# A change to a kernel

A Trainium2 kernel in raw Bass. Each change is traced through the code before it is run; then its result is given, and at the end why.

## The inputs

From the reference program:

~~~python
kernel_name = 'mk_gnn_ffn_d1_gnn_r16_c94e8f'
~~~

The reference program's inputs, by name, type and shape:

~~~text
x: float32 [3125, 768]
src: int32 [50000]
dst: int32 [50000]
L0_gnn_W1: float32 [768, 768]
L0_gnn_a_src1: float32 [8, 96]
L0_gnn_a_dst1: float32 [8, 96]
L0_gnn_b1: float32 [768]
L0_gnn_W2: float32 [768, 768]
L0_gnn_a_src2: float32 [1, 768]
L0_gnn_a_dst2: float32 [1, 768]
L0_gnn_b2: float32 [768]
L0_ffn_router_w: float32 [8, 768]
L0_ffn_probe_w: float32 [24, 768]
L0_ffn_router_emb: float32 [8, 24]
L0_ffn_fatigue: float32 [8]
L0_ffn_energy: float32 [8]
L0_ffn_w_fast1: float32 [8, 768, 192]
L0_ffn_w_slow1: float32 [8, 768, 192]
L0_ffn_h_fast1: float32 [8, 768, 192]
L0_ffn_m_gate1: float32 [8]
L0_ffn_b1: float32 [8, 192]
L0_ffn_w_fast2: float32 [8, 192, 768]
L0_ffn_w_slow2: float32 [8, 192, 768]
L0_ffn_h_fast2: float32 [8, 192, 768]
L0_ffn_m_gate2: float32 [8]
L0_ffn_b2: float32 [8, 768]
~~~

## The kernel

This version passes the check below. Parts that the changes do not touch are left out, as marked.

~~~python
import concourse.bass as bass
from concourse import mybir
from contextlib import ExitStack
P = 128
N, C, E = 3125, 768, 50000
NB = -(-N // P)
NP = NB * P
KC = C // P
NT = 392
EP = NT * P
RING = 14
UN = 14
BATCH = 7
# ... lines 14 to 21 left out
LOOKS = 3
PER = PICKS // LOOKS
GATHERS = UN - PICKS
GT = 8
# ... lines 26 to 34 stand in the diff
QUOTA = 3
ROW_GROUPS = ((0, 4), (4, 4), (8, 4), (12, 4), (16, 4), (20, 2), (22, 2), (24, 1))
LO = 2 * GPB
GPB1 = 3
LO1 = 2 * GPB1
LOOK_BLOCKS1 = GROUPS // GPB1
US = 7
# ... lines 42 to 46 left out
ROW = 776
# ... lines 48 to 51 left out
NE, HID, DR = 8, 192, 24
# ... lines 53 to 55 left out
LATE = UNITS - EARLY
# ... lines 57 to 73 left out
class Steps:
    def __init__(self, eng, sem):
        self.eng, self.sem, self.base, self.n = eng, sem, 0, 0
    def step(self, ins, hold=None):
        self.n += 1
        ins.then_inc(self.sem, 1)
        self.eng.wait_ge(self.sem, self.base + self.n)
        if hold:
            self.eng.sem_inc(hold, 1)
    def loop(self, turn, n):
        self.start, self.size = self.base + self.n, n
        self.base, self.n = turn * n + self.start, 0
    def done(self, turns):
        assert self.n == self.size, (self.n, self.size)
        self.base, self.n = self.start + turns * self.size, 0
def gnn_ffn(nc, io, out):
    with ExitStack() as ctx:
        def sb(name, shape, dt=f32):
            return ctx.enter_context(nc.sbuf_tensor(name, shape, dt))
        part_sems, parts_run = [], [0]
        ids = sorted(nc.free_semaphores)
        def sem(name):
            half = len(ids) // 2
            assert len(part_sems) < half
            part_sems.append(nc.alloc_semaphore(name=name, num=ids[parts_run[0] % 2 * half + len(part_sems)]))
            return part_sems[-1]
        def run(part, *args):
            part(*args)
# ... lines 102 to 119 left out
        ring = sb("ring", [P, 7 * ROW])
# ... lines 121 to 124 left out
        def part(n, of=work):
# ... lines 126 to 128 left out
        raw = [part(ROW) for _ in range(2)]
        xn = [part(C) for _ in range(2)]
        tmp = [part(C) for _ in range(2)]
        xT = [part(C).rearrange("p (k n) -> p k n", k=KC) for _ in range(2)]
# ... lines 133 to 142 left out
        msg_rows = ([ring[:, k * ROW:(k + 1) * ROW] for k in range(7)] + [agg_part(ROW) for _ in range(4)]
# ... lines 144 to 165 left out
        carry = sb("carry", [P, 3, 8])
# ... lines 167 to 175 left out
        mps = ctx.enter_context(nc.psum_tensor("mps", [P, 2, 512], f32))
        narrow = [mps[:, sl % 2, sl // 2 * P:(sl // 2 + 1) * P] for sl in range(SB)]
        bank_user = (1, 3, 2, 2, 2)
        def blocks(eng, body, st=None, steps=0, first=0, last=NB):
            n = (last - first) // 2
            with eng.Fori(0, n) as i:
                if st:
                    st.loop(i, 2 * steps)
                body(i * 2 + first, first % 2, i + first // 2)
                body(i * 2 + (first + 1), (first + 1) % 2, i + (first + 1) // 2)
            if st:
                st.done(n)
            if (last - first) % 2:
                body(last - 1, (last - 1) % 2, (last - 1) // 2)
        def fives(eng, body, st=None, steps=0):
# ... lines 191 to 196 left out
        def pipelined(eng, stages, st=None, steps=0):
            deepest, turns = max(lag for _, lag in stages), NB // SB
            assert turns * SB == NB
            def place(turn, j):
                for fn, lag in stages:
                    back, sl = divmod(j - lag, SB)
                    if isinstance(turn, int) and not 0 <= turn * SB + j - lag < NB:
                        continue
                    fn((turn + back) * SB + sl, sl, turn + back)
            for j in range(SB):
                place(0, j)
            with eng.Fori(1, turns) as i:
                if st:
                    st.loop(i - 1, steps * SB)
                for j in range(SB):
                    place(i, j)
# ... lines 213 to 221 left out
        def setup():
            misc, made = sem("setup_in"), sem("setup_pool")
            with nc.Block() as block:
# ... lines 225 to 230 left out
                def _(pool):
# ... lines 232 to 237 left out
                    nc.gpsimd.affine_select(out=ident[:, :], in_=ident[:, :], compare_op=ALU.not_equal, fill=1.0,
                                            base=0, pattern=[[-1, P]], channel_multiplier=1)
        def features():
            H = HEADS[0]
            L = "_f0"
# ... lines 243 to 253 left out
                def spot(n):
                    at[0] += n
                    assert at[0] <= of.shape[1], (at[0], of.shape)
                    return of[:, at[0] - n:at[0]]
# ... lines 258 to 260 left out
            a_vec, wa_tmp = [spot(C) for _ in range(2)], spot(C)
# ... lines 262 to 271 left out
            pcol, before, win_dst, ends = spot_w(1), spot_w(1), spot_w(1), spot_w(2)
# ... lines 273 to 286 left out
            with nc.Block() as block:
                @block.sync
                def _(sp):
# ... lines 290 to 299 left out
                    for place, off in ((prev, 0), (cur, 1), (nxt, 2)):
                        sp.dma_start(place, flat[off:off + EP].rearrange("(p t) -> p t", p=P)).then_inc(dst_in, 16)
# ... lines 302 to 323 left out
                def _(pool):
                    st = Steps(pool, chain_p)
                    st.step(nc.gpsimd.memset(tri, 1.0))
                    nc.gpsimd.affine_select(out=tri, in_=tri, compare_op=ALU.is_gt, fill=0.0, base=0,
                                            pattern=[[1, P]], channel_multiplier=-1).then_inc(made, 1)
# ... lines 329 to 342 left out
                def _(dve):
# ... lines 344 to 366 left out
                    def openings():
# ... lines 368 to 385 left out
                        dve.sem_inc(open_set, 1)
# ... lines 387 to 419 left out
                    for b in range(NB):
# ... lines 421 to 423 left out
                        if b == 0:
                            dve.wait_ge(hist_ps, 1)
                            st.step(V.tensor_copy(small[:, 0, :], index_ps[:, 0:NB]))
                            dve.sem_inc(cnt_ready, 1)
# ... lines 428 to 435 left out
                        if b == KC // 2:
                            dve.sem_inc(wa_done, 1)
# ... lines 438 to 451 left out
                        if b == 14:
# ... lines 453 to 455 left out
                            dve.sem_inc(open_set, 1)
# ... lines 457 to 466 left out
                def _(pe):
# ... lines 468 to 475 left out
                    def node_scores(g, k):
                        first, n = ROW_GROUPS[g]
                        if k == 0:
                            pe.wait_ge(h_ready, first + n)
# ... lines 480 to 485 left out
                    def scores_back(g):
                        pe.wait_ge(lT_ready, g + 1)
                        first, n = ROW_GROUPS[g]
# ... lines 489 to 522 left out
                def _(act):
# ... lines 524 to 527 left out
                    def normalised(b):
# ... lines 529 to 531 left out
                        nc.scalar.activation(xn[b % 3], rows[b % RB], ACT.Identity, bias=shift[b % 3], scale=st2[b % 3][:, 1:2]
# ... lines 533 to 537 left out
                    def scores_out(g):
                        act.wait_ge(lT_ps, g + 1)
                        first, n = ROW_GROUPS[g]
                        nc.scalar.activation(scores_T[:, first * P:(first + n) * P], places[g % 2][:, 0:n * P], ACT.Copy).then_inc(lT_ready, 1)
# ... lines 542 to 555 left out
        def features_next():
            H = HEADS[0]
            L = "_f1"
# ... lines 559 to 561 left out
            rows = [ring[:, j * ROW:(j + 1) * ROW] for j in range(RB)]
            y = [work[:, j * C:(j + 1) * C] for j in range(3)]
            low = [edges[:, j * C:(j + 1) * C] for j in range(3)]
            bias = edges[:, 3 * C:4 * C]
            scores_T = edges[0:2, 4 * C:4 * C + NP]
            banks = [tps, acc[:, 0:2, :], acc[:, 2:4, :]]
            places = [mps[0:2, j, 0:P] for j in range(2)]
# ... lines 569 to 571 left out
            first = 4 * C + NP
            unit = [edges[:, first + j * C:first + (j + 1) * C] for j in range(EARLY)]
            scales = edges[:, first + EARLY * C:first + EARLY * C + 4 * EARLY]
            def part(name, j):
                return io[name][j:j + 1, :, :].rearrange("a p n -> (a p) n")
            with nc.Block() as block:
                @block.sync
                def _(sp):
# ... lines 580 to 582 left out
                    sp.dma_start(bias, io["b1g"].partition_broadcast(P)).then_inc(b_in, 16)
# ... lines 584 to 587 left out
                    for b in range(RB, NB):
                        sp.wait_ge(y_ready, b - RB + 1)
                        load(b)
                        if b - RB < EARLY:
                            sp.dma_start(unit[b - RB], part("w_slow", b - RB)).then_inc(unit_in[b - RB], 16)
# ... lines 593 to 599 left out
                def _(pool):
                    for j in range(EARLY + 1):
                        if j < EARLY:
                            pool.wait_ge(scaled, j + 1)
                            pool.dma_start(unit[j], part("w_hebb", j), accum_op=ALU.add).then_inc(unit_hebb[j], 16)
                        if j > 0:
                            pool.wait_ge(unit_hebb[j - 1], 16)
                            pool.dma_start(unit[j - 1], part("w_fast", j - 1), accum_op=ALU.add).then_inc(unit_fast[j - 1], 16)
                @block.vector
                def _(dve):
                    st = Steps(dve, chain_v)
                    V = nc.vector
                    def quotients(b):
# ... lines 613 to 619 left out
                        for h in range(H):
                            cols = slice(h * (C // H), (h + 1) * (C // H))
                            ins = V.scalar_tensor_tensor(y[b % 3][:, cols], row[:, h, 0:HC - 1], z[:, h:h + 1], bias[:, cols],
# ... lines 623 to 638 left out
                def _(pe):
# ... lines 640 to 662 left out
                    for b in range(NB):
                        m = nc.tensor.transpose(mps[:, 0, b * 16:b * 16 + 2], scores_T[:, b * P:(b + 1) * P], ident[0:2, 0:2])
                    m.then_inc(al_ps, 1)
                @block.scalar
                def _(act):
                    def negatives(b):
# ... lines 669 to 671 left out
                        nc.scalar.activation(low[b % 3].rearrange("p (a n) -> p a n", a=2), banks[b % 3][:, :, 0:3 * P],
                                             ACT.Relu, scale=-1.0).then_inc(neg_ready, 1)
                    def exps(b):
                        act.wait_ge(neg_ready, b + 1)
                        nc.scalar.activation(low[b % 3], low[b % 3], ACT.Exp, scale=-1.0).then_inc(exp_ready, 1)
# ... lines 677 to 679 left out
                    def scale(j):
                        act.wait_ge(unit_in[j], 16)
                        for a in range(4):
                            quarter = unit[j][:, a * (C // 4):(a + 1) * (C // 4)]
                            ins = nc.scalar.activation(quarter, quarter, ACT.Copy, scale=scales[:, j * 4 + a:j * 4 + a + 1])
                        ins.then_inc(scaled, 1)
                    act.wait_ge(scale_in, 16)
                    for b in range(NB):
# ... lines 688 to 691 left out
                        if 0 <= b - 5 < EARLY:
                            scale(b - 5)
# ... lines 694 to 696 left out
                    nc.scalar.activation(al_node[:, :, 0:2], mps[:, 0, 0:NB * 16].rearrange("p (b h) -> p b h", b=NB)[:, :, 0:2],
# ... lines 698 to 700 left out
        def products_scores_first():
            H = HEADS[0]
            L = "_p"
            slot_ready, mm_done, row_ready, tick_a, tick_v, chain_v = (
                sem(n + L) for n in ("slot_ready", "mm_done", "row_ready", "tick_a", "tick_v", "dve"))
            st_out = [sem(f"st_out{h}" + L) for h in range(2)]
            col_set, ones_set, pick_ready, look_ps, look_used, vec_in = (
# ... lines 708 to 713 stand in the diff
            src_s, first_s, top, dst_s = (values(j, H) for j in range(4))
            peak = ex = first_s
            EW = NT * 8
            at = [2 * EW]
            def spot(n):
                at[0] += n
                assert at[0] <= 3 * EW
# ... lines 721 to 730 stand in the diff
            heads = [r.rearrange("p (h c) -> p h c", h=H) for r in raw]
# ... lines 732 to 738 stand in the diff
                    for b in range(NB):
                        pool.indirect_dma_start(first_val[0], bass.IndirectOffsetOnAxis(ap=first_idx[:, b:b + 1], axis=0),
                                                al_node[:, b, H:2 * H], None, bounds_check=EP - 1,
                                                oob_is_err=False).then_inc(first_st, 16)
                    for t in range(LOOKED, NT):
                        n = t - LOOKED
                        if n % PACE == 0:
                            pool.wait_ge(look_ps, max(1, n * FIRST_GROUPS // (NT - LOOKED) - 2))
# ... lines 747 to 749 left out
                def _(sp):
                    def low_bits(G, g):
                        sp.dma_start(lo_b[g], lo_rows[G * (GF * P):(G + 1) * (GF * P)].partition_broadcast(P)).then_inc(lo_in[g], 16)
# ... lines 753 to 756 left out
                    for g in range(LO):
# ... lines 758 to 762 left out
                    for G in range(LO, FIRST_GROUPS):
                        sp.wait_ge(pick_ready, G - LO + 1)
                        low_bits(G, G % LO)
                        if G % LO == LO - 1 and 2 <= G // LO + 1 < KC:
                            chunk(G // LO + 1)
                        if G == FIRST_GROUPS // 2:
                            sp.wait_ge(first_st, 16 * NB)
                            sp.dma_start(first_s, first_val[0].rearrange("(p t) h -> p t h", p=P)).then_inc(first_in, 16)
                    sp.wait_ge(ex_ready, 1)
                    sp.dma_start(edge_ex[0].rearrange("(p t) h -> p t h", p=P), src_s).then_inc(ex_st, 16)
                    sp.wait_ge(ex_st, 16)
# ... lines 774 to 786 stand in the diff
                        for k in range(KC):
                            before(k)
                            if k == 0:
                                pe.wait_ge(slot_ready, b + 1)
                                pe.wait_ge(row_ready, b + 1)
                            for c in range(2):
                                m = nc.tensor.matmul(acc[:, sl * 2 + c, 0:C // 2], xT[sl][:, k, :], wg[:, k, c * (C // 2):(c + 1) * (C // 2)],
# ... lines 794 to 802 stand in the diff
                    def carry_back(n, place):
                        pe.wait_ge(row_done, n + 1)
                        src = row_scan[0:H, place, 1:P + 1] if place == 1 else row_scan[0:H, place, 0:P]
                        nc.tensor.transpose(mps[:, 1, 0:H], src, ident[0:H, 0:H]).then_inc(carry_ps, 1)
                    def weights_out(h):
# ... lines 808 to 810 left out
                            pe.wait_ge(exT_ready, h - 1)
                        for c in range(4):
                            m = nc.tensor.transpose(tps[:, h % 2, c * R:(c + 1) * R],
                                                    rows[0:R, c, :].rearrange("r (q h) -> r q h", h=H)[:, :, h], ident[0:R, 0:R])
# ... lines 815 to 821 stand in the diff
                             (FB + 1, 1): lambda: carry_back(1, 0),
                             (FB + 3, 1): lambda: carry_out(2, top[:, 0, :]),
                             (FB + 3, 2): lambda: carry_back(2, 1),
                             (NB - 1, 0): lambda: weights_out(0),
# ... lines 826 to 832 left out
                    for b in range(LOOK_BLOCKS, NB):
                        products(b, b % 2, late_lookups(b) if LOOK_BLOCKS + 2 <= b < FB else before_chunk(b))
# ... lines 835 to 837 left out
                def _(act):
                    act.sem_inc(mm_done, 2)
                    act.sem_inc(row_ready, 2)
                    act.wait_ge(ones_set, 2)
                    for sl in range(2):
                        act.sem_inc(st_out[sl], 16)
                    def slot(b, sl):
                        act.wait_ge(mm_done, b + 1)
                        act.sem_inc(tick_a, 1)
# ... lines 847 to 852 left out
                                                       acc[:, sl * 2 + c, 0:C // 2].rearrange("p (h c) -> p h c", h=H // 2), ACT.Copy)
                        ins.then_inc(row_ready, 1)
                        act.wait_ge(row_ready, b + 3)
                        act.dma_start(feat_tab[0][b * P:(b + 1) * P, :], raw[sl]).then_inc(st_out[sl], 16)
# ... lines 857 to 866 stand in the diff
                        body(b, b % 2, b // 2)
                        if b == FB + 5:
                            act.wait_ge(d_ready, 1)
# ... lines 870 to 875 left out
                def _(dve):
                    st = Steps(dve, chain_v)
                    V = nc.vector
                    dve.sem_inc(look_used, 2)
                    scores = al_node[:, :, 0:H].rearrange("p b h -> p h b")
                    rest_v = rest.rearrange("p (h b) -> p h b", h=H)
                    parts = [table[:, c, :].rearrange("p (h b) -> p h b", h=H) for c in range(3)]
                    st.step(V.tensor_copy(parts[0], scores))
                    st.step(V.tensor_tensor(rest_v, scores, parts[0], ALU.subtract))
                    st.step(V.tensor_copy(parts[1], rest_v))
                    st.step(V.tensor_tensor(rest_v, rest_v, parts[1], ALU.subtract))
# ... lines 887 to 897 stand in the diff
                        dve.wait_ge(look_ps, G + 1)
                        dve.sem_inc(tick_v, 1)
                        for a in range(2):
                            ins = V.tensor_tensor(prod[:, a * 2 * W:(a + 1) * 2 * W].rearrange("p (t h n) -> p t h n", t=2, h=H),
                                                  look[j][:, a, 0:2 * W].rearrange("p (t h n) -> p t h n", t=2, h=H),
                                                  mask[:, a * 2:(a + 1) * 2, :].unsqueeze(2).to_broadcast([P, 2, H, NB]), ALU.mult)
                        st.step(ins)
                        dve.sem_inc(look_used, 1)
                        st.step(V.tensor_reduce(edges[:, ds(G * (GF * H), GF * H)], prod.rearrange("p (t n) -> p t n", n=NB), AX, ALU.add))
                    def next_attention(k, s, n):
                        dve.wait_ge(chunk_in[s], n * 16 + 16)
                        dve.sem_inc(tick_v, 1)
# ... lines 910 to 922 stand in the diff
                    def scan(out, x, reset, init, ops, back):
                        for h in range(H):
                            o, r, v = out[:, :, h], reset[:, :], x[:, :, h]
# ... lines 926 to 929 left out
                    def whole_scan(n, place, out, x, reset, ops, back, init):
                        scan(out, x, reset, init, ops, back)
                        dve.sem_inc(last_ready, 1)
                        dve.wait_ge(row_ps, n + 1)
                        o = row_scan[0:H, place, 0:P] if back else row_scan[0:H, place, 1:P + 1]
                        r, v = row_rst[0:H, place, :], mps[0:H, 0, 0:P]
                        if back:
                            o, r, v = o[:, ::-1], r[:, ::-1], v[:, ::-1]
                        V.tensor_tensor_scan(o, r, v, init, *ops).then_inc(row_done, 1)
                        dve.wait_ge(carry_ps, n + 1)
                        st.step(V.tensor_copy(carry[:, place, 0:H], mps[:, 1, 0:H]))
                        scan(out, x, reset, carry[:, place, :], ops, back)
                    held, most = (ALU.mult, ALU.add), (ALU.add, ALU.max)
# ... lines 943 to 950 stand in the diff
                    whole_scan(2, 1, top, peak, rst_b, most, True, NEG)
                    st.step(V.tensor_tensor(src_s, src_s, dst_s, ALU.add))
                    st.step(V.tensor_tensor(top, top, dst_s, ALU.add))
# ... lines 954 to 956 left out
        def products_scores():
            L = "_q"
            slot_ready, mm_done, row_ready = (sem(n + L) for n in ("slot_ready", "mm_done", "row_ready"))
            tick_a, tick_v, tick_p, chain_v = (sem(n + L) for n in ("tick_a", "tick_v", "tick_p", "dve"))
            st_out = [sem(f"st_out{h}" + L) for h in range(2)]
            col_set, scale_in, pick_ready, look_ps, look_used = (
                sem(n + L) for n in ("col_set", "scale_in", "pick", "look_ps", "look_used"))
            lo_in = [sem(f"lo_in{g}" + L) for g in range(LO1)]
# ... lines 965 to 972 left out
            def spot(n):
                at[0] += n
                assert at[0] <= edges.shape[1]
                return edges[:, at[0] - n:at[0]]
            def spot_r(n):
                at_r[0] += n
                assert at_r[0] <= ring.shape[1]
                return ring[:, at_r[0] - n:at_r[0]]
            ex = spot(NT)
            src_s, peak_s, top, first_s, dst_s, hi_s = (spot(NT) for _ in range(6))
            mask = spot(GT * NB).rearrange("p (t n) -> p t n", t=GT)
            prod = spot(3 * GT * NB)
            pick = [spot(GT * P // 2).bitcast(bf16) for _ in range(2)]
            table = spot(3 * NB // 2 + 1).bitcast(bf16)[:, 0:3 * NB]
            rest, pcol, scales = spot(NB), spot(1), spot(4 * LATE)
            unit = [spot(C) for _ in range(US)]
            lo_b = [spot_r(GT * P // 2).bitcast(bf16) for _ in range(LO1)]
# ... lines 990 to 992 left out
            look = (tps, mps)
            with nc.Block() as block:
                @block.gpsimd
                def _(pool):
                    nc.gpsimd.iota(pcol, pattern=[[0, 1]], base=0, channel_multiplier=1,
                                   allow_small_or_imprecise_dtypes=True).then_inc(col_set, 1)
# ... lines 999 to 1004 left out
                    def part(name, j):
                        return io[name][EARLY + j:EARLY + j + 1, :, :].rearrange("a p n -> (a p) n")
                    for j in range(LATE + 1):
                        if j < LATE:
                            pool.wait_ge(scaled, j + 1)
                            pool.dma_start(unit[j % US], part("w_hebb", j), accum_op=ALU.add).then_inc(unit_hebb[j % US], 16)
                        if j > 0:
                            pool.wait_ge(unit_hebb[(j - 1) % US], (j - 1) // US * 16 + 16)
                            pool.dma_start(unit[(j - 1) % US], part("w_fast", j - 1), accum_op=ALU.add).then_inc(unit_fast[(j - 1) % US], 16)
# ... lines 1014 to 1018 left out
                def _(sp):
                    def low_bits(G, g):
                        sp.dma_start(lo_b[g], lo_rows[ds(G * (GT * P), GT * P)].partition_broadcast(P)).then_inc(lo_in[g], 16)
# ... lines 1022 to 1036 left out
                    for G in range(GROUPS - LO1):
                        sp.wait_ge(pick_ready, G + 1)
                        sp.dma_start(lo_b[G % LO1], lo_rows[(G + LO1) * (GT * P):(G + LO1 + 1) * (GT * P)].partition_broadcast(P)
                                     ).then_inc(lo_in[G % LO1], 16)
                        if G % 2 == 1 and loaded < US:
                            load(loaded)
                            loaded += 1
                        if G == SCAN_AT:
                            sp.wait_ge(first_st, 16 * NB)
                            sp.dma_start(first_s, first_val[1].rearrange("(p t) h -> p (t h)", p=P)).then_inc(first_in, 16)
                        if G >= SCAN_AT and (G - SCAN_AT) * LATE >= (stored + 1) * GPB1 * NB:
# ... lines 1048 to 1067 left out
                def _(pe):
                    def lookup(G, j):
                        pe.wait_ge(pick_ready, G + 1)
                        pe.wait_ge(look_used, G + 1)
                        for c in range(GT):
                            m = nc.tensor.matmul(look[j][:, c // 4, (c % 4) * 3 * NB:(c % 4 + 1) * 3 * NB],
                                                 pick[j][:, c * P:(c + 1) * P], table, start=True, stop=True)
                        m.then_inc(look_ps, 1)
                    def products(b, sl, before):
                        for k in range(KC):
                            before(k)
                            if k == 0:
                                pe.wait_ge(slot_ready, b + 1)
                                pe.wait_ge(row_ready, b + 1)
                            for c in range(2):
                                m = nc.tensor.matmul(acc[:, sl * 2 + c, 0:C // 2], xT[sl][:, k, :], wg[:, k, c * (C // 2):(c + 1) * (C // 2)],
                                                     start=(k == 0), stop=(k == KC - 1))
                        m.then_inc(mm_done, 1)
                    turn_of = {1: 0, 3: 1, 5: 2}
                    assert len(turn_of) == GPB1
                    with pe.Fori(0, LOOK_BLOCKS1 // 2) as i:
                        for j in range(2):
                            products(i * 2 + j, j, lambda k: lookup(i * LO1 + (j * GPB1 + turn_of[k]), (j * GPB1 + turn_of[k]) % 2) if k in turn_of else None)
                    lookup(GROUPS - 1, 0)
                    def carry_out(n, col):
                        pe.wait_ge(last_ready, n + 1)
                        nc.tensor.transpose(mps[0:1, 0, 0:P], col, ident[:, :]).then_inc(row_ps, 1)
                    def carry_back(n, place):
                        pe.wait_ge(row_done, n + 1)
                        src = row_scan[0:1, place, 1:P + 1] if place == 1 else row_scan[0:1, place, 0:P]
                        nc.tensor.transpose(mps[:, 1, 0:1], src, ident[0:1, 0:1]).then_inc(carry_ps, 1)
# ... lines 1099 to 1116 left out
                    for b in range(LOOK_BLOCKS1, LOOK_BLOCKS1 + 7):
                        products(b, b % 2, before_chunk(b))
                    first = LOOK_BLOCKS1 + 7
                    assert first % 2 == 1 and (NB - first) % 2 == 0
                    with pe.Fori(0, (NB - first) // 2) as i:
                        for j in range(2):
                            products(i * 2 + (first + j), (first + j) % 2, lambda k: None)
                @block.scalar
                def _(act):
                    act.sem_inc(mm_done, 2)
                    act.sem_inc(row_ready, 2)
                    for sl in range(2):
                        act.sem_inc(st_out[sl], 16)
                    def slot(b, sl):
                        act.wait_ge(mm_done, b + 1)
                        act.sem_inc(tick_a, 1)
# ... lines 1133 to 1141 left out
                    def scale(j):
                        act.wait_ge(unit_in[j % US], j // US * 16 + 16)
                        for a in range(4):
                            part = unit[j % US][:, a * (C // 4):(a + 1) * (C // 4)]
# ... lines 1146 to 1170 left out
                def _(dve):
                    st = Steps(dve, chain_v)
                    V = nc.vector
                    dve.sem_inc(look_used, 2)
# ... lines 1175 to 1183 left out
                    dve.wait_ge(col_set, 1)
                    def picks(G, j, g, n):
                        dve.wait_ge(lo_in[g], n * 16 + 16)
                        dve.sem_inc(tick_v, 1)
                        V.tensor_scalar(pick[j], lo_b[g], pcol, None, ALU.is_equal).then_inc(pick_ready, 1)
                    def masked(G, j):
                        st.step(V.tensor_tensor(mask, iota_f[:, 0:NB].unsqueeze(1).to_broadcast([P, GT, NB]),
                                                hi_s[:, ds(G * GT, GT)].unsqueeze(2).to_broadcast([P, GT, NB]), ALU.is_equal))
                        dve.wait_ge(look_ps, G + 1)
                        dve.sem_inc(tick_v, 1)
# ... lines 1194 to 1198 left out
                        dve.sem_inc(look_used, 1)
# ... lines 1200 to 1213 left out
                    def whole_scan(n, place, out, x, reset, ops, back, init):
                        scan(out, x, reset, init, ops, back)
                        dve.sem_inc(last_ready, 1)
# ... lines 1217 to 1235 left out
        def aggregate():
            H = HEADS[0]
            L = "_a0"
# ... lines 1239 to 1248 left out
            with nc.Block() as block:
# ... lines 1250 to 1259 left out
                def _(dve):
                    V = nc.vector
                    near = iota_ps.unsqueeze(1)
                    def hots(i, j):
                        first = i * UN + j * BATCH
                        if i > 0:
                            dve.wait_ge(batch_mm, i * 2 + j)
                        V.tensor_tensor(onehot[:, j * BATCH:(j + 1) * BATCH, :], near.to_broadcast([P, BATCH, WIN]),
                                        dst_rel[:, first:first + BATCH].unsqueeze(2).to_broadcast([P, BATCH, WIN]),
                                        ALU.is_equal).then_inc(hot_ready, 1)
# ... lines 1270 to 1286 left out
                    V.tensor_tensor(hot_x, near.to_broadcast([P, NW, WIN]),
                                    dst_open[:, :].unsqueeze(2).to_broadcast([P, NW, WIN]), ALU.is_equal).then_inc(table_ready, 1)
# ... lines 1289 to 1357 left out
                def _(act):
# ... lines 1359 to 1363 left out
                    act.sem_inc(flushed, 1)
# ... lines 1365 to 1382 left out
        def aggregate_rows():
            L = "_a1"
# ... lines 1385 to 1397 left out
            def spot(n):
                at[0] += n
                assert at[0] <= edges.shape[1]
                return edges[:, at[0] - n:at[0]]
            ex, bias = spot(NT), spot(C)
            xs = [spot(C) for _ in range(XB)]
            part = spot(1)
            rows = msg_rows + [spot(ROW) for _ in range(RING - len(msg_rows))]
            assert at[0] <= 2 * NT * 8
            with nc.Block() as block:
# ... lines 1408 to 1418 left out
                def _(sp):
                    sp.dma_start(bias, io["b2g"].partition_broadcast(P)).then_inc(bias_in, 16)
# ... lines 1421 to 1434 left out
                def _(dve):
# ... lines 1436 to 1444 left out
                    def next_hot(q):
                        if q < NW:
                            if q >= 3:
                                dve.wait_ge(open_mm, q - 1)
                            V.tensor_scalar(next_x[q % 2], iota_f[:, 0:WIN], dst_open[:, q:q + 1], ex_open[:, q:q + 1],
                                            ALU.is_equal, ALU.mult).then_inc(open_ready, 1)
                    dve.sem_inc(flushed, 1)
# ... lines 1452 to 1553 left out
                def _(act):
                    act.wait_ge(table_ready, 1)
                    for i in range(TURNS):
                        for j in range(2):
                            n, first = i * 2 + j, i * UN + j * BATCH
                            if n > 0:
                                act.wait_ge(hot_ready, n)
                            for k in range(BATCH):
                                ins = nc.scalar.activation(gaps[j][:, k, :], iota_f[:, 0:WIN], ACT.Abs,
                                                           bias=neg_dst[:, first + k:first + k + 1])
# ... lines 1564 to 1567 left out
                            for k in range(BATCH):
                                ins = nc.scalar.activation(onehot[:, j * BATCH + k, :], gaps[j][:, k, :], ACT.Relu,
                                                           bias=ex[:, first + k:first + k + 1],
                                                           scale=neg_ex[:, first + k:first + k + 1])
# ... lines 1572 to 1574 left out
        def route():
            L = "_r"
# ... lines 1577 to 1582 left out
            tri_set, tick_p, b1_in, lT_ps, lT_ready, place_ready, place_used, place_done = (
                sem(n + L) for n in ("tri_set", "tick_p", "b1_in", "lT_ps", "lT_ready", "place", "place_used", "place_done"))
            def cutter(of):
                at = [0]
                def spot(n):
                    at[0] += n
                    assert at[0] <= of.shape[1], (at[0], of.shape)
                    return of[:, at[0] - n:at[0]]
# ... lines 1591 to 1613 left out
            with nc.Block() as block:
                @block.sync
                def _(sp):
                    def load(b):
                        sp.dma_start(nrm[b % RB], mid_norm[b * P:(b + 1) * P, :]).then_inc(in_ld[b % RB], 16)
                    def unit(j):
                        place, at = (big, j) if j < W1_UNITS + NE else (w2b, j - W1_UNITS - NE)
# ... lines 1621 to 1640 left out
                def _(pool):
# ... lines 1642 to 1644 left out
                    nc.gpsimd.affine_select(out=tri, in_=tri, compare_op=ALU.is_gt, fill=0.0, base=0,
                                            pattern=[[1, P]], channel_multiplier=-1)
# ... lines 1647 to 1700 left out
                def _(act):
# ... lines 1702 to 1723 left out
                    def middle(b):
                        nc.scalar.activation(nrm[b % RB], nrm[b % RB], ACT.Identity, bias=mid_stats[:, b, 0:1],
                                             scale=mid_stats[:, b, 1:2]).then_inc(mid_ready, 1)
# ... lines 1727 to 1860 left out
        def experts():
            L = "_e"
# ... lines 1863 to 1866 left out
            chain_v, tick_v, y_free = sem("dve" + L), sem("tick_v" + L), sem("y_free" + L)
            W = HID + 1
            at = [0]
            def spot(n):
                at[0] += n
                assert at[0] <= 6 * C
                return edges[:, at[0] - n:at[0]]
# ... lines 1874 to 1879 left out
            with nc.Block() as block:
                @block.gpsimd
                def _(pool):
                    pool.sem_inc(xT_ps, TU)
                    pool.sem_inc(y_free, TU)
# ... lines 1885 to 1888 left out
                    def added(t):
# ... lines 1890 to 1896 left out
                        if t > 0:
                            pool.sem_inc(y_free, 1)
# ... lines 1899 to 1911 left out
                def _(pe):
                    regs = [pe.alloc_register(f"tile_exp{k}") for k in range(TU + 1)]
                    def transposes(t, k, turn):
                        pe.wait_ge(x_in[k], turn * 16 + 16)
# ... lines 1916 to 1927 left out
                    def hidden_transposes(t, k):
# ... lines 1929 to 1931 left out
                        nc.tensor.transpose(acc[0:HB + 1, 3, P:2 * P], hid[k][:, P:W], ident[:, :]).then_inc(hT_ps, 1)
# ... lines 1933 to 1944 left out
                    def turn(i, first=False, last=False):
# ... lines 1946 to 1966 left out
                def _(act):
                    act.sem_inc(xT_ready, 1)
                    act.sem_inc(hT_ready, 1)
                    act.sem_inc(y_ready, TU)
# ... lines 1971 to 1980 left out
                    def turn(i, first=False, last=False):
# ... lines 1982 to 1999 left out
                def _(dve):
                    V = nc.vector
                    dve.sem_inc(h_used, 1)
                    st = Steps(dve, chain_v)
                    regs = [dve.alloc_register(f"tile_exp_v{k}") for k in range(TU)]
                    with dve.Fori(0, n_turns) as i:
# ... lines 2006 to 2008 left out
                        for k in range(TU):
# ... lines 2010 to 2012 left out
                            dve.sem_inc(tick_v, 1)
                            st.step(V.tensor_tensor(pre[k], acc[:, 2, 0:HID], b1_all[:, ds(e[k] * HID, HID)], ALU.add))
                            dve.sem_inc(h_used, 1)
# ... lines 2016 to 2053 left out
    for name, part in (("w_fast", "w_fast"), ("w_slow", "w_slow"), ("w_hebb", "h_fast")):
# ... lines 2055 to 2074 left out
~~~

## The check

Each version is built for the chip and then run in the instruction-level simulator with its race detector on. The run must end, and the outputs must be finite and agree with the reference within bounds. A version can fail by a data race, a semaphore race, a deadlock, NaN or inf, wrong values, a read of memory that it has not written, or a refusal by the build. The simulator fills memory that was never written with NaN and refuses most reads of bytes that still belong to an earlier tile. The race detector takes semaphore waits and drains, with what follows from them, as order. Queue order serves between TensorE's matmuls and transposes, except in the row-tile case below; on another engine it does not order a compute instruction's write after an earlier compute instruction's read, whatever the distance. It also counts as data races, when nothing orders them, two engines on one PSUM bank and 32-partition quadrant, reads included; two matmuls from different row tiles of one tiling mode into one bank and quadrant; and two Pool instructions in which different Q7 cores both read or both write the same 16 partitions, the cores being counted from each operand's start partition. A wait on an engine's compute instruction covers its earlier compute instructions. Most reads of SBUF or PSUM bytes last written under another tensor's name are refused, padding included.

## Change 1, to the kernel above

~~~diff
--- before.py
+++ after.py
@@ -26,9 +26,9 @@
 GROUPS = NT // GT
 GPB = 4
 LOOK_BLOCKS = GROUPS // GPB
-FB = LOOK_BLOCKS + 4
+FB = LOOK_BLOCKS + 5
 GF = 4
-FIRST_GROUPS = (LOOK_BLOCKS + 2) * GPB
+FIRST_GROUPS = (LOOK_BLOCKS + 3) * GPB
 LOOKED = FIRST_GROUPS * GF
 PACE = 8
 SCORES_FROM = 5
@@ -708,6 +708,7 @@
                 sem(n + L) for n in ("col_set", "ones_set", "pick", "look_ps", "look_used", "vec_in"))
             lo_in, chunk_in = [sem(f"lo_in{g}" + L) for g in range(LO)], [sem(f"chunk_in{j}" + L) for j in range(2)]
             chunk_used, gather_in, first_st, first_in = (sem(n + L) for n in ("chunk_used", "gather_in", "first_st", "first_in"))
+            pick_apart, table_set = sem("pick_apart" + L), sem("table_set" + L)
             ex_ready, ex_st, ex_in, exT_ps, exT_ready = (sem(n + L) for n in ("ex_ready", "ex_st", "ex_in", "exT_ps", "exT_ready"))
             last_ready, row_ps, row_done, carry_ps, d_ready = (
                 sem(n + L) for n in ("last", "row_ps", "row_done", "carry_ps", "d_ready"))
@@ -721,10 +722,12 @@
                 return edges[:, at[0] - n:at[0]]
             W = H * NB
             mask, prod = spot(GF * NB).rearrange("p (t n) -> p t n", t=GF), spot(GF * W)
-            pick = [spot(GF * P // 2).bitcast(bf16) for _ in range(2)]
+            one, minus_col = spot(1), spot(1)
             table = spot(3 * W // 2 + 1).bitcast(bf16)[:, 0:3 * W].rearrange("p (c n) -> p c n", c=3)
-            rest, pcol, hi_s, wa_tmp = spot(W), spot(1), spot(NT), spot(C)
+            rest, hi_s, wa_tmp = spot(W), spot(NT), spot(C)
             lo_b = [ring[:, g * (GF * P // 2):(g + 1) * (GF * P // 2)].bitcast(bf16) for g in range(LO)]
+            pick, gap = ([ring[:, (LO + first + g) * (GF * P // 2):(LO + first + g + 1) * (GF * P // 2)].bitcast(bf16) for g in range(GPB)]
+                         for first in (0, GPB))
             R = NT // 4
             rows = ring[:, 0:4 * P * H].rearrange("p (c n) -> p c n", c=4)
             look = (tps, mps)
@@ -732,7 +735,8 @@
             with nc.Block() as block:
                 @block.gpsimd
                 def _(pool):
-                    nc.gpsimd.iota(pcol, pattern=[[0, 1]], base=0, channel_multiplier=1,
+                    nc.gpsimd.memset(one, 1.0).then_inc(col_set, 1)
+                    nc.gpsimd.iota(minus_col, pattern=[[0, 1]], base=0, channel_multiplier=-1,
                                    allow_small_or_imprecise_dtypes=True).then_inc(col_set, 1)
                     for sl in range(2):
                         nc.gpsimd.memset(heads[sl][:, :, HC - 1], 1.0).then_inc(ones_set, 1)
@@ -774,13 +778,14 @@
                     sp.dma_start(rows[0:R, :, :], edge_ex[0].rearrange("(c r q) h -> r c (q h)", c=4, q=P)).then_inc(ex_in, 16)
                 @block.tensor
                 def _(pe):
-                    def lookup(G, j):
+                    def lookup(G, turn):
+                        j = turn % 2
                         pe.wait_ge(pick_ready, G + 1)
                         pe.wait_ge(look_used, G + 1)
                         for c in range(GF):
                             for part in range(3):
                                 m = nc.tensor.matmul(look[j][:, c // 2, (c % 2) * W:(c % 2 + 1) * W],
-                                                     pick[j][:, c * P:(c + 1) * P], table[:, part, :],
+                                                     pick[turn][:, c * P:(c + 1) * P], table[:, part, :],
                                                      start=(part == 0), stop=(part == 2))
                         m.then_inc(look_ps, 1)
                     def products(b, sl, before):
@@ -794,9 +799,10 @@
                                                      start=(k == 0), stop=(k == KC - 1))
                         m.then_inc(mm_done, 1)
                     turn_of = {1: 0, 2: 1, 4: 2, 5: 3}
+                    pe.wait_ge(table_set, 1)
                     with pe.Fori(0, LOOK_BLOCKS // 2) as i:
                         for j in range(2):
-                            products(i * 2 + j, j, lambda k: lookup(i * LO + (j * GPB + turn_of[k]), turn_of[k] % 2) if k in turn_of else None)
+                            products(i * 2 + j, j, lambda k: lookup(i * LO + (j * GPB + turn_of[k]), turn_of[k]) if k in turn_of else None)
                     def carry_out(n, col):
                         pe.wait_ge(last_ready, n + 1)
                         nc.tensor.transpose(mps[0:H, 0, 0:P], col, ident[:, :]).then_inc(row_ps, 1)
@@ -815,7 +821,7 @@
                         m.then_inc(exT_ps, 1)
                     def late_lookups(b):
                         first = (b - 2) * GPB
-                        return lambda k: lookup(first + turn_of[k], turn_of[k] % 2) if k in turn_of else None
+                        return lambda k: lookup(first + turn_of[k], turn_of[k]) if k in turn_of else None
                     steps = {(LOOK_BLOCKS, 5): lambda: carry_out(0, dst_s[:, NT - 1, :]),
                              (LOOK_BLOCKS + 1, 1): lambda: carry_back(0, 2),
                              (FB + 1, 0): lambda: carry_out(1, peak[:, NT - 1, :]),
@@ -857,10 +863,30 @@
                     def weights_in(h):
                         act.wait_ge(exT_ps, h + 1)
                         nc.scalar.activation(ex[:, :, h], tps[:, h % 2, 0:NT], ACT.Copy).then_inc(exT_ready, 1)
+                    def picks(first):
+                        for half in range(0, GPB, 2):
+                            for turn in range(half, half + 2):
+                                G = first + turn
+                                act.wait_ge(lo_in[G % LO], G // LO * 16 + 16)
+                                ins = nc.scalar.activation(gap[turn], lo_b[G % LO], ACT.Abs, bias=minus_col)
+                            ins.then_inc(pick_apart, 1)
+                            act.wait_ge(pick_apart, first // 2 + half // 2 + 1)
+                            for turn in range(half, half + 2):
+                                G = first + turn
+                                if G >= GPB:
+                                    act.wait_ge(look_ps, G - GPB + 1)
+                                nc.scalar.activation(pick[turn], gap[turn], ACT.Relu, bias=one, scale=-1.0).then_inc(pick_ready, 1)
+                    late = {LOOK_BLOCKS + 1 + n: LOOK_BLOCKS * GPB + n * GPB for n in range(FIRST_GROUPS // GPB - LOOK_BLOCKS)}
                     slot(0, 0)
+                    act.wait_ge(col_set, 2)
+                    picks(0)
                     for b in range(NB):
                         if b + 1 < NB:
                             slot(b + 1, (b + 1) % 2)
+                        if b + 1 < LOOK_BLOCKS:
+                            picks((b + 1) * GPB)
+                        if b in late:
+                            picks(late[b])
                         if b == NB - 1:
                             for h in range(KC):
                                 weights_in(h)
@@ -887,11 +913,7 @@
                     st.step(V.tensor_copy(parts[2], rest_v))
                     st.step(V.tensor_single_scalar(hi_s.bitcast(i32), src_p[:, :], 7, ALU.logical_shift_right))
                     st.step(V.tensor_copy(hi_s, hi_s.bitcast(i32)))
-                    dve.wait_ge(col_set, 1)
-                    def picks(G, j, g, n):
-                        dve.wait_ge(lo_in[g], n * 16 + 16)
-                        dve.sem_inc(tick_v, 1)
-                        V.tensor_scalar(pick[j], lo_b[g], pcol, None, ALU.is_equal).then_inc(pick_ready, 1)
+                    dve.sem_inc(table_set, 1)
                     def masked(G, j):
                         st.step(V.tensor_tensor(mask, iota_f[:, 0:NB].unsqueeze(1).to_broadcast([P, GF, NB]),
                                                 hi_s[:, ds(G * GF, GF)].unsqueeze(2).to_broadcast([P, GF, NB]), ALU.is_equal))
@@ -910,13 +932,11 @@
                         for j in range(2):
                             attention_weights(st, 1, k, j, tmp[s], xn[j], wa_tmp)
                         dve.sem_inc(chunk_used, 1)
-                    picks(0, 0, 0, 0)
                     dve.wait_ge(vec_in, 32)
                     with dve.Fori(0, KC // 2) as i:
                         st.loop(i, 2 * (LO * 3 + 4))
                         for s in range(2):
                             for g in range(LO):
-                                picks((i * 2 + s) * LO + (g + 1), (g + 1) % 2, (g + 1) % LO, i * 2 + (s + (g + 1) // LO))
                                 masked((i * 2 + s) * LO + g, g % 2)
                             next_attention(i * 2 + s, s, i)
                     st.done(KC // 2)
@@ -943,8 +963,6 @@
                     dve.wait_ge(first_in, 16)
                     whole_scan(0, 2, dst_s, first_s, keep, held, False, 0.0)
                     for G in range(KC * LO, FIRST_GROUPS):
-                        if G + 1 < FIRST_GROUPS:
-                            picks(G + 1, (G + 1) % 2, (G + 1) % LO, (G + 1) // LO)
                         masked(G, G % 2)
                     dve.wait_ge(gather_in, 16 * (NT - LOOKED))
                     whole_scan(1, 0, peak, src_s, rst_f, most, False, NEG)
~~~

### Trace

1. Hunks in order.
- Constants: FB 16 to 17, FIRST_GROUPS 56 to 60, hence LOOKED 224 to 240.
- Semaphores: `pick_apart` and `table_set` are added.
- Space: `pick` leaves `edges`; four `pick` and four `gap` tiles go into `ring`; `one` and `minus_col` replace `pcol`.
- Pool: memset of `one` and iota of `minus_col`, each raising `col_set`.
- PE: `lookup(G, turn)` reads `pick[turn]` and writes `look[turn % 2]`; a `table_set` wait is added; the Fori and `late_lookups` pass the turn.
- ACT: new `picks(first)`, with Abs into `gap` and Relu into `pick`, raising `pick_ready`; called for blocks 0 to 11 and at b = 13, 14, 15.
- DVE: `picks` and its calls are removed, `sem_inc(table_set)` added.

2. Constants by hand. GROUPS = 392 // 8 = 49, LOOK_BLOCKS = 12, LO = 8, KC = 6. The loops cover G 0 to 47. `late_lookups` runs for b = 14, 15, 16 with first = 48, 52, 56, so G 48 to 59, which equals FIRST_GROUPS. `late` is {13: 48, 14: 52, 15: 56}. SP chunks fire at G = 15, 23, 31, 39 for chunks 2 to 5; G = 55 gives 7, which is refused by `< KC`. The counts close.

3. Space. A tile is 4 * 128 // 2 = 256 floats. `lo_b` takes ring 0:2048, `pick` 2048:3072, `gap` 3072:4096, and ring is 7 * 776 = 5432 wide. `rows` takes 4096 floats when H = 8. Its DMA follows `ex_ready`, which the final scans precede; those come after `masked(59)`, hence after lookup 59 and after pick 59. The overlap is ordered. `edges` use shrinks by 511 floats.

4. Values. Abs(lo - p) is an integer up to 127, exact in bf16. Relu(1 - gap) is 1 at zero and 0 elsewhere. ScalarE computes func(scale * in + bias) with [128,1] pointer operands, so both forms are legal. ACT waits `col_set` 2, covering both Pool writes. `table_set` is raised after the stepped writes of `table`. Values close.

5. Is `gap` rewritten under an unfinished Relu? Same-engine write after read on ACT needs a wait or an explicit drain. In block n, Abs2 and Abs3 raise `pick_apart` and the wait on it also covers Relu0 and Relu1. In block n+1, Abs0 and Abs1 rewrite gap 0 and 1, already covered. Their `pick_apart` wait covers Relu2 and Relu3 of block n before Abs2 and Abs3. The counts run 1, 2 for first = 0 and 3, 4 for first = 4, matching `first // 2 + half // 2 + 1`. Closed.

6. `pick[turn]` at G waits `look_ps >= G - 3`, so lookup G-4 has finished reading. For `lo_b`, SP waits `pick_ready >= G - LO + 1`; the Relu of G-8 follows a wait on its Abs. Closed.

7. Deadlock? At b = 0 ACT has done picks(0), does slot(1), then picks(4), whose Relus wait `look_ps` 1 to 4. Lookups 0 to 3 sit in products(0) and need pick_ready up to 4, already given, and `look_used` from DVE. At b = 11 no picks run. At b = 13 picks(48) waits `look_ps` 45 to 48, supplied by products(11). At b = 15 picks(56) waits up to 56, from lookups 52 to 55 in products(15), whose picks came at b = 14. No cycle appears in the printed lines.

8. The waits that went with the removed DVE `picks`. Formerly, `pick_ready` for G = 49 was raised by DVE inside `for G in range(KC * LO, FIRST_GROUPS)`, after `whole_scan(0, 2, ...)`. PE waits `pick_ready >= 50` in lookup 49, so that wait also put lookup 49 after everything the scan read. Now ACT raises it. Is the scan's PSUM use still ordered?

9. Scan 0 uses `mps`. PE `carry_out(0)` at (12, 5) writes mps bank 0; DVE scans it and raises `row_done`. PE `carry_back(0, 2)` at (13, 1) waits `row_done` 1 and writes `mps[:, 1, 0:H]`, raising `carry_ps`. DVE then does `dve.wait_ge(carry_ps, n + 1)` and `V.tensor_copy(carry[:, place, 0:H], mps[:, 1, 0:H])`. The bank 0 read is covered by `row_done`; the bank 1 read finishes later and raises only `chain_v`.

10. Lookup 49 is turn 1, at b = 14, k = 2. It writes `look[1]` = mps, with c = 2, 3 going to bank 1 from column 0, the very columns of the carry. Its waits:
- `pick_ready >= 50`: raised by ACT in picks(48) at b = 13, after `pick_apart`, `lo_in` and `look_ps` up to 46. SP loads of G = 48, 49 need pick_ready 41, 42 and `first_st`. None depends on the carry copy.
- `look_used >= 50`: the initial 2 plus masked 0 to 47, all before scan 0.
- products(14): `slot_ready` 15 and `row_ready` 15. Printed ACT lines wait on PE's `mm_done`, its own `row_ready` and picks; the rest of `slot` and `body` are left out. No printed wait there reaches DVE's chain.

11. Could lookup 48 help? It needs `look_used >= 49`, earlier still. Lookup 50 needs 51, raised by masked(48) after the scan, but it comes after lookup 49. So the read of mps bank 1 on DVE and the write of lookup 49 are unordered. The same bank and all quadrants are touched, so it is both a data race and a bank conflict. The Trainium skill's "PSUM — Partial Sum Buffer" asks for a semaphore guard by bank and quadrant between engines. That the copy normally runs well before lookup 49 gives no order to a detector following waits.

12. Later scans: `carry_out(1)` at b = 18 waits `last_ready` 2, after masked(59), and no lookup follows. Pool gathers wait at most 144 * 60 // 152 - 2 = 54 on `look_ps`, which reaches 60. These close.

13. Weighing. Sizes, values, buffer reuse inside ACT and progress all hold. The one fault is the order lost when `pick_ready` moved from DVE to ACT: lookup 49 may write mps bank 1 while DVE still has to read the scan carry there. It holds on every schedule for a wait-based detector unless an unseen line adds an order. A data race is the forecast.

Verdict before the run: it fails with a data race (chance of passing: 10 in 100).

### Result

The version failed with a data race.

~~~text
PsumBankConflict: PSUM bank conflict (core 0): PE WRITE(mps) and the earlier DVE READ(mps) both use PSUM bank 7, partitions 0-31, and nothing orders them: the earlier instruction is DVE instruction #521 and engine PE is only synchronized with DVE instructions through #520.
Prior Instruction I-3697 : DVE TensorCopy wait:S[carry_ps_p]>=1 out=[dt.float32@carry_set+16:[[24, 128], [1, 8]]] in=[dt.float32@mps_set+512:[[1024, 128], [1, 8]]]  update:S[dve_p]++1
Current Instruction I-2209 :  PE Matmult out=[dt.float32@mps_set+512:[[1024, 128], [1, 200]]] in=[dt.bfloat16@edges_set+14348:[[25088, 128], [1, 200]], dt.bfloat16@ring_set+4864:[[10864, 128], [1, 128]]] start_tensor_calc=True stop_tensor_calc=False tile_size=(128, 128) tile_position=(0, 0) 
~~~

## Trying a fix

Steps 9 to 11 found this fault: DVE #521 copies `mps[:, 1, 0:H]`, PSUM bank 7, and lookup 49's Matmult overwrites it while PE knows DVE through #520. A second count on `table_set` after scan 0, awaited before the late lookups, restores the lost order.

~~~diff
--- before.py
+++ after.py
@@ -822,4 +822,6 @@
                     def late_lookups(b):
                         first = (b - 2) * GPB
+                        if b == LOOK_BLOCKS + 2:
+                            pe.wait_ge(table_set, 2)
                         return lambda k: lookup(first + turn_of[k], turn_of[k]) if k in turn_of else None
                     steps = {(LOOK_BLOCKS, 5): lambda: carry_out(0, dst_s[:, NT - 1, :]),
@@ -963,4 +965,5 @@
                     dve.wait_ge(first_in, 16)
                     whole_scan(0, 2, dst_s, first_s, keep, held, False, 0.0)
+                    dve.sem_inc(table_set, 1)
                     for G in range(KC * LO, FIRST_GROUPS):
                         masked(G, G % 2)
~~~

The carry copy is stepped, so the second `table_set` increment follows its completion, and PE takes it before `products(14)`. Scan 0 needs PE only up to `carry_back` at b = 13, so no cycle arises. Both increments come from DVE in order, and no semaphore is added. Scans 1 and 2 follow all lookups. The remaining risk is a second fault behind the first, likely in left-out lines. Chance of passing: 86 in 100.

The patched version passed the check.

The run confirms that the second count of `table_set` removes the conflict and that no second fault stood behind it; the patched version was not run on a chip. It cures the fault by a real wait. The order is wider than needed: PE also waits until DVE has passed the second pass of scan 0, before all of products(14) and lookup 48. Raising the count right after the stepped copy would do.

## Why change 1 failed

The check's rule decides: two engines on one PSUM bank and quadrant need an order made of waits. Before the change, DVE raised the 50th `pick_ready` in `picks(G + 1, ...)` at G = 48, after scan 0, so the wait in lookup 49 ordered the copy too.

The PSUM page of the Trainium skill gives the same hazard on the chip: nothing arbitrates, and overlap raises `PSUM_COLLISION` and can corrupt the read. A late copy would also read lookup output. The printed work between makes overlap unlikely.

The trace in hindsight. The forecast was right, and by the real cause. Step 10 decided it, with step 8 finding the order that left with the DVE `picks`; both hold. Step 10 spoke only of printed waits; the message adds that no unseen line of `slot` or `body` orders the copy. The patched version supports the closures of steps 2 to 7 and 12 for the simulator, since it keeps the same constants, ring layout, ACT picks and waits.

To carry over. When the instructions that raise a semaphore move to another engine, list what else each wait on it ordered, such as an earlier PSUM read on the old engine, and check that each later access from another engine to that bank and quadrant is still ordered after that read, directly or through other waits.
